# A change to a kernel

A Trainium2 kernel in raw Bass. Each change is traced through the code before it is run; then its result is given, and at the end why.

## The inputs

The reference program's inputs, by name, type and shape:

~~~text
x: float32 [4096, 128]
adj: float32 [4096, 4096]
L0_gnn_W1: float32 [128, 128]
L0_gnn_b1: float32 [128]
L0_gnn_W2: float32 [128, 128]
L0_gnn_b2: float32 [128]
L1_gnn_ff0_w: float32 [2, 128, 128]
L1_gnn_ff1_w: float32 [2, 128, 128]
L1_gnn_attn_w: float32 [2, 256]
L1_gnn_g1: float32 [128]
L1_gnn_b1: float32 [128]
L1_gnn_g2: float32 [128]
L1_gnn_b2: float32 [128]
~~~

## The kernel

This version passes the check below. Parts that the changes do not touch are left out, as marked.

~~~python
from contextlib import ExitStack
import concourse.bass as bass
from concourse import mybir
F32 = mybir.dt.float32
BF16 = mybir.dt.bfloat16
U8 = mybir.dt.uint8
I32 = mybir.dt.int32
ALU = mybir.AluOpType
ACT = mybir.ActivationFunctionType
AX_X = mybir.AxisListType.X
P = 128
GW = 512
BPG = GW // P
WIDE = 1024
JB = 2
RING = 4
SLOPE = 0.01
WINDOW = 48.0
LN_EPS = 1e-5
TINY = 1e-30
class Count:
    def __init__(self, turn, step, start):
        self.turn, self.step, self.start = turn, step, start
    def __mul__(self, by):
        return Count(self.turn, self.step * by, self.start * by)
    def __add__(self, more):
        return Count(self.turn, self.step, self.start + more)
    def __sub__(self, less):
        return self + -less
def at_turn(count):
    if isinstance(count, Count):
        assert count.start >= 0, count.start
        return count.turn * count.step + count.start
    return count
def bcast(column, n):
    return column.unsqueeze(2).broadcast_to([column.shape[0], column.shape[1], n])
def build(nc, t, out):
    N, C = t["x"].shape
    K = t["ff0"].shape[0]
    B = N // P
    NG = N // GW
    NI = B // RING
    SN = 2
    G = N // WIDE
    GB = WIDE // P
    NC = B // JB
    TS = 4
    assert C == P and K == 2 and RING == BPG and NI > 3 and NG == 8 and G == 4 and NC == 16
    mask_dram = nc.dram_tensor("mask", [B, P, N], U8).ap()
    s_dram = nc.dram_tensor("s_src", [K, N], F32).ap()
    ctx = ExitStack()
    with ctx:
        block_scope = ctx
        def sb(name, shape, dtype, scope=None):
            return (scope or block_scope).enter_context(nc.sbuf_tensor(name, shape, dtype))
        def sem(name):
            return block_scope.enter_context(nc.semaphore(name))
        W = sb("W", [P, 4, B, C], F32)
        Z0, X1, Z1, ACC = range(4)
# ... lines 60 to 68 left out
        mixed = sb("mixed", [P, K, 2 * C + 1], F32)
# ... lines 70 to 73 left out
        y_bias = sb("y_bias", [P, K, C], F32)
        half = sb("half", [P, B], F32)
# ... lines 76 to 97 left out
        factor = sb("factor", [P, B], F32)
# ... lines 99 to 105 left out
        rs = sb("rs", [P, GB], F32)
        fin_bn = sb("fin_bn", [P, GB, 6], F32)
        fin_mv = sb("fin_mv", [P, GB, 2], F32)
        fin_scale = sb("fin_scale", [P, GB], F32)
        fin_shift = sb("fin_shift", [P, GB], F32)
# ... lines 111 to 135 left out
        T = sb("T", [P, TS, JB, WIDE], F32)
        mring = sb("mring", [P, TS, JB, WIDE], U8)
        Yw = sb("Yw", [P, B, C], F32)
        Rrow = sb("Rrow", [P, 2, WIDE], F32)
        A = sb("A", [P, B, 2 * C + 1], F32)
        numS = sb("numS", [P, WIDE], F32)
        mix = sb("mix", [P, GB, 2, C], F32)
        squares = sb("squares", [P, GB, C], F32)
        final = sb("final", [P, GB, C], F32)
        ps = ctx.enter_context(nc.psum_tensor("ps", [P, 8, GW], F32))
        def sems(names):
            return [sem(name) for name in names.split()]
        x_loaded = [sem(f"x_loaded{k}") for k in range(NG)]
# ... lines 149 to 170 left out
        row_in, row_capped, row_ready, relu_made, t_made, chunk_done = sems(
            "row_in row_capped row_ready relu_made t_made chunk_done")
        ref_step, drop_ready, factor_ready, kept = sems("ref_step drop_ready factor_ready kept")
        num_copied, fold_done, fold_read, inv_ready, att_made, squared, rs_step, rs_ready = sems(
            "num_copied fold_done fold_read inv_ready att_made squared rs_step rs_ready")
        y_scaled, y_ready, exp_y_ready, elu_low, elu_ready, sum_ready = sems(
            "y_scaled y_ready exp_y_ready elu_low elu_ready sum_ready")
        fin_stats, fin_moments, fin_step, fin_scaled, fin_shifted, out_ready, stored = sems(
            "fin_stats fin_moments fin_step fin_scaled fin_shifted out_ready stored")
        act_gate, dve_gate, pool_gate, sp_gate = sems("act_gate dve_gate pool_gate sp_gate")
        adj_rows = t["adj"].rearrange("(b p) n -> b p n", p=P)
        adj_cols = t["adjT"].rearrange("(b p) n -> b p n", p=P)
        out_v = out.rearrange("(b p) c -> p b c", p=P)
        def block_of(tensor, b):
            return tensor[:, bass.ds(b, 1), :].rearrange("p o n -> p (o n)")
        def row_of(tensor, g):
            return tensor[:, bass.ds(g * GW, GW)]
        def bank(g):
            return ps[:, bass.ds(g, 1), :].rearrange("p o n -> p (o n)")
        def dram_block(tensor, b):
            return tensor[bass.ds(b, 1), :, :].rearrange("o p n -> (o p) n")
        def group(k):
            return slice(k * BPG, (k + 1) * BPG)
        def cols(k, n=P):
            return slice(k * n, (k + 1) * n)
        FIRST = [(w1[:, :], t["W1"]), (b1bc[:, :], t["b1"].partition_broadcast(P)),
                 (b2bc[:, :], t["b2"].partition_broadcast(P))]
        CONSTS = [
# ... lines 199 to 205 left out
        ALL_CONSTS = 16 * len(CONSTS)
        ALL_FIRST = 16 * len(FIRST)
        ROW_CREDIT, COL_CREDIT = 2, RING
        STORE_CREDIT = 16
        MASK_CREDIT = B + COL_CREDIT
        AHEAD = LATE = 2
        ROUNDS = NI - 2
        FIRST_TURNS = [(u, B - RING + u) for u in range(RING)] + [(u, u) for u in range(AHEAD)]
        LAG = 2
        ROW_FROM = [max(0, b - LAG + 1) for b in range(B)]
        MAX_PASSES = 1 << 12
        STATS, MOMENTS, SHIFT = 1, 2, 3
        TURN = SHIFT + 1
        ZR = B // 2
        Z_EARLY = 8
        PHASE = NC
        def more_passes(eng):
            eng.wait_ge(npass_ready, 1)
            return eng.value_load(npass[0:1, 0:1], min_val=0, max_val=MAX_PASSES)
        def head_slice(tensor, h):
            return tensor[:, bass.ds(h, 1), :].rearrange("p o n -> p (o n)")
        def blocks_of(k, part=None):
            lo = k * GB + (0 if part is None else part * BPG)
            return slice(lo, lo + (GB if part is None else BPG))
        def half_of(part):
            return slice(part * BPG, (part + 1) * BPG)
        def mixed_half(part, which):
            return mix[:, half_of(part), bass.ds(which, 1), :].rearrange("p b o c -> p b (o c)")
        def plane(which, blocks):
            return W[:, bass.ds(which, 1), blocks, :].rearrange("p o b c -> p (o b) c")
        block = ctx.enter_context(nc.Block())
        @block.sync
        def _(sp):
            sp.wait_ge(x_loaded[NG // 2], 16)
            for b in range(B):
                u, lo = b % RING, ROW_FROM[b] * P
                sp.wait_ge(rowsum_done, b + 1)
                sp.dma_start(rowbuf[:, u % 2, lo:], adj_rows[b, :, lo:]).then_inc(row_loaded[u % 2], 16)
                sp.wait_ge(pe_block, b + 1)
                if b >= RING:
                    sp.wait_ge(colacc_done, b - RING + 1)
                sp.dma_start(colbuf[:, u, :], adj_cols[b, :, :]).then_inc(col_loaded[u], 16)
            sp.wait_ge(colacc_done, B - LAG)
            for u in range(AHEAD):
                sp.wait_ge(rowsum_done, B + ROW_CREDIT)
                sp.dma_start(rowbuf[:, u, :], dram_block(adj_cols, u)).then_inc(row_loaded[u], 16)
            def reload(u, b, turn):
                sp.wait_ge(pe_block, turn + (1 + MASK_CREDIT))
                sp.wait_ge(mask_made, turn + (1 + MASK_CREDIT))
                sp.dma_start(colbuf[:, u, :], dram_block(adj_cols, b)).then_inc(col_loaded[u], 16)
            for u in range(RING):
                reload(u, AHEAD + u, u)
# ... lines 258 to 262 left out
            def source_row(h, g):
                sp.dma_start(Rrow[:, g % 2, :], s_dram[bass.ds(h, 1), cols(g, WIDE)].rearrange("o n -> (o n)").partition_broadcast(P))\
                    .then_inc(row_in, 16)
            def store(f, k):
                sp.wait_ge(out_ready, at_turn(f + 1))
                sp.dma_start(out_v[:, blocks_of(k), :], final[:, :, :]).then_inc(stored, 16)
            def phase(q, g, next_h, f):
                for c in range(NC):
                    sp.wait_ge(t_made, at_turn(q * (G * NC) + (g * NC + c + 1)))
                    sp.dma_start(mring[:, c % TS, :, :],
                                 mask_dram[cols(c, JB), :, cols(g, WIDE)].rearrange("b p n -> p b n"))\
                        .then_inc(mask_loaded[c % TS], 16)
                    if c == 6:
                        if not (isinstance(q, int) and g == 0):
                            sp.wait_ge(relu_made, at_turn(q * (G * NC) + g * NC))
                        source_row(next_h, (g + 1) % G)
                    if c == NC - 1 and f is not None:
                        store(f, (g - 2) % G)
            sp.wait_ge(agg_done, 2 * NG)
            for s in range(SN):
                sp.wait_ge(mask_stored[s], 16 * (B // SN) + STORE_CREDIT)
            sp.sem_inc(stored, 16)
            sp.wait_ge(s_stored, 16)
            source_row(0, 0)
            n = None
            for g in range(G):
                if g == G - 1:
                    more = more_passes(sp)
                phase(0, g, 0 if g < G - 1 else (more == 0), None)
            with sp.Fori(0, more * 2 + 1) as turn:
                q = Count(turn, 1, 1)
                for g in range(G):
                    phase(q, g, (turn >= more) if g < G - 1 else (turn + 1 >= more), q * G + (g - G))
            last_phase = Count(more, 2 * G, 2 * G - 1)
            store(last_phase - 3, G - 2)
            store(last_phase - 2, G - 1)
            sp.wait_ge(stored, at_turn(last_phase * 16))
            sp.sem_inc(sp_gate, 1)
        @block.gpsimd
        def _(pool):
            pool.memset(ident[:, :], 0.0).then_inc(ident_ready, 1)
            pool.memset(half[:, :], -0.5).then_inc(ident_ready, 1)
            pool.wait_ge(ident_ready, 2)
            pool.affine_select(out=ident[:, :], in_=ident[:, :], compare_op=ALU.not_equal, fill=1.0, base=0,
                               pattern=[[-1, P]], channel_multiplier=1).then_inc(ident_ready, 1)
            pool.wait_ge(ident_ready, 3)
            pool.tensor_copy(ident_u8[:, :], ident[:, :]).then_inc(ident_ready, 1)
            pool.memset(keeps[:, 0:1], 1.0).then_inc(consts_ready, 1)
            pool.memset(keeps[:, 1:2], 0.0).then_inc(consts_ready, 1)
            pool.memset(mixed[:, :, 2 * C:2 * C + 1], 1.0 / C).then_inc(consts_ready, 1)
            pool.wait_ge(first_loaded, ALL_FIRST)
            for k in range(NG):
# ... lines 315 to 329 left out
            def pstep(instruction):
                done[0] += 1
                instruction.then_inc(pool_step, 1)
                pool.wait_ge(pool_step, done[0])
            for k in range(NG):
                pool.wait_ge(moments_ready, k + 1)
                pstep(pool.tensor_scalar(rstd[:, group(k)], mv[:, group(k), 1], LN_EPS, 1.0, ALU.add, ALU.mult))
                pool.tensor_tensor(rstd[:, group(k)], rstd[:, group(k)], half[:, group(k)], ALU.pow).then_inc(scale_ready, 1)
                pool.wait_ge(scale_ready, k + 1)
                r = r2[:, group(k)]
                pstep(pool.tensor_tensor(r, rstd[:, group(k)], rstd[:, group(k)], ALU.mult))
                pstep(pool.tensor_tensor(r, r, mv[:, group(k), 1], ALU.mult))
                pstep(pool.tensor_scalar(r, r, LN_EPS, 1.0, ALU.add, ALU.mult))
                pool.tensor_tensor(r, r, half[:, group(k)], ALU.pow).then_inc(r2_ready, 1)
            pool.wait_ge(span_ready, 1)
            pool.partition_all_reduce(top[:, :], span[:, :], P, bass.bass_isa.ReduceOp.max).then_inc(top_ready, 1)
            def row_scale(m, part):
                u = m * 2 + part
                pool.wait_ge(squared, at_turn(u + 1))
                pool.sem_inc(pool_gate, 1)
                pool.tensor_scalar(rs[:, half_of(part)], sumsq[:, half_of(part)], 1.0 / C, LN_EPS, ALU.mult, ALU.add)\
                    .then_inc(rs_step, 1)
                pool.wait_ge(rs_step, at_turn(u + 1))
                pool.tensor_tensor(rs[:, half_of(part)], rs[:, half_of(part)], half[:, 0:BPG], ALU.pow).then_inc(rs_ready, 1)
            def final_scale(f):
                pool.wait_ge(fin_moments, at_turn(f + 1))
                pool.sem_inc(pool_gate, 1)
                pool.tensor_scalar(fin_scale[:, :], fin_mv[:, :, 1], LN_EPS, 1.0, ALU.add, ALU.mult).then_inc(fin_step, 1)
                pool.wait_ge(fin_step, at_turn(f + 1))
                pool.tensor_tensor(fin_scale[:, :], fin_scale[:, :], half[:, 0:GB], ALU.pow).then_inc(fin_scaled, 1)
            for g in range(1, G):
                for part in range(2):
# ... lines 362 to 364 left out
                q = Count(turn, 1, 1)
                for g in range(G):
                    final_scale(q * G + (g - G))
                    for part in range(2):
                        row_scale(q * G + (g - 1), part)
            last_phase = Count(more, 2 * G, 2 * G - 1)
            final_scale(last_phase - 3)
            for part in range(2):
                row_scale(last_phase, part)
            final_scale(last_phase - 2)
        @block.scalar
        def _(act):
            for dst, src in FIRST:
                act.dma_start(dst, src).then_inc(first_loaded, 16)
            for k in range(NG):
                act.dma_start(x1[:, group(k), :], t["x"].rearrange("(b p) c -> p b c", p=P)[:, group(k), :])\
                    .then_inc(x_loaded[k], 16)
            for s in range(SN):
                act.sem_inc(mask_stored[s], STORE_CREDIT)
            for i in range(NG + 1):
                k = i
                if k < NG:
                    act.wait_ge(xT_done, k + 1)
                    act.activation(xT0[:, cols(k, GW)], ps[:, k, :], ACT.Copy).then_inc(xT_ready, 1)
                k = i - 1
                if k >= 0:
# ... lines 391 to 395 left out
            for b in range(B):
                act.wait_ge(row_loaded[b % 2], 16 * (b // 2 + 1))
                row = rowbuf[:, b % 2, ROW_FROM[b] * P:]
                act.activation(row, row, ACT.Copy, accum_out=rowpart[:, b % 2:b % 2 + 1]).then_inc(rowsum_done, 1)
                act.wait_ge(deg_ready, b + 1)
                act.activation(small[:, 3:4], small[:, 1:2], ACT.Sqrt).then_inc(root_ready, 1)
# ... lines 402 to 407 left out
            for head in range(K):
                at = (1 - head) * C
                act.activation(mixed[:, head, at:at + C], ps[:, 0, cols(head)], ACT.Copy).then_inc(weights_read, 1)
            act.activation(wa[:, :], ps[:, 0, K * C:K * (C + 2)], ACT.Copy).then_inc(weights_read, 1)
            act.wait_ge(g_ready, NG)
            def supply(turn, u, b, tile):
                act.wait_ge(pe_block, turn + (MASK_CREDIT - 1))
                act.activation(stat[:, u, :], block_of(xw_g, b), ACT.Copy).then_inc(g_copied, 1)
                act.wait_ge(mask_made, turn + (1 + MASK_CREDIT))
                act.dma_start(dram_block(mask_dram, b), mtile[:, tile, :]).then_inc(mask_stored[tile], 16)
# ... lines 418 to 441 left out
            def read_z(r):
                act.wait_ge(z_done, r + 1)
                act.activation(W[:, Z0:Z1 + 1:2, 2 * r:2 * r + 2, :],
                               ps[:, 4 + r % 4, :].rearrange("p (b h c) -> p h b c", b=2, h=K), ACT.Copy).then_inc(z_read, 1)
# ... lines 446 to 451 left out
            def turn_weights(q):
                if not isinstance(q, int):
                    act.wait_ge(relu_made, at_turn(q * (G * NC)))
                act.wait_ge(below_ready, at_turn(q + 1))
                act.activation(ratio[:, :], below[:, :], ACT.Exp, scale=1.0 - SLOPE)
                act.activation(weight[:, :], below[:, :], ACT.Exp, scale=SLOPE).then_inc(exp_ready, 1)
                act.wait_ge(exp_ready, at_turn(q + 1))
            def exp_row(ph, slot):
                act.wait_ge(row_capped, at_turn(ph + 1))
                act.activation(Rrow[:, slot, :], Rrow[:, slot, :], ACT.Exp, scale=1.0 - SLOPE).then_inc(row_ready, 1)
            def relus(q, g, c):
                at = q * (G * NC) + (g * NC + c)
                act.wait_ge(chunk_done, at_turn(at + 1))
                if c == 0:
                    act.wait_ge(row_ready, at_turn(q * G + (g + 1)))
                for j in range(JB):
                    last = act.activation(T[:, c % TS, j, :], Rrow[:, g % 2, :], ACT.Relu,
                                          scale=ratio[:, c * JB + j:c * JB + j + 1], bias=small[:, 8:9])
                last.then_inc(relu_made, 1)
            def exp_factor(q, g):
                act.wait_ge(drop_ready, at_turn(q * G + (g - G + 1)))
                act.activation(factor[:, blocks_of(g)], drop[:, :], ACT.Exp).then_inc(factor_ready, 1)
            def copy_sums(m, k):
                act.wait_ge(chunk_done, at_turn(m * NC + (NC + TS)))
                if not (isinstance(m, int) and m == 0):
                    act.wait_ge(fold_done, at_turn(m * 2))
                lo = (k % 2) * 2
                act.activation(numS[:, :], ps[:, lo:lo + 2, :].rearrange("p a n -> p (a n)"), ACT.Copy).then_inc(num_copied, 1)
            def square(m, h, part):
                u = m * 2 + part
                act.wait_ge(att_made, at_turn(u + 1))
                act.sem_inc(act_gate, 1)
                for i in range(part * BPG, (part + 1) * BPG):
                    last = act.activation(squares[:, i, :], mix[:, i, bass.ds(1 - h, 1), :].rearrange("p o c -> p (o c)"),
                                          ACT.Square, accum_out=sumsq[:, i:i + 1])
                last.then_inc(squared, 1)
            def scale_y(m, h, part):
                u = m * 2 + part
                act.wait_ge(rs_ready, at_turn(u + 1))
                act.sem_inc(act_gate, 1)
                for i in range(part * BPG, (part + 1) * BPG):
                    last = act.activation(mix[:, i, bass.ds(1 - h, 1), :].rearrange("p o c -> p (o c)"),
                                          mix[:, i, bass.ds(h, 1), :].rearrange("p o c -> p (o c)"),
                                          ACT.Copy, scale=rs[:, i:i + 1])
                last.then_inc(y_scaled, 1)
            def exp_y(m, h, part):
                u = m * 2 + part
                act.wait_ge(y_ready, at_turn(u + 1))
                act.sem_inc(act_gate, 1)
                act.activation(mixed_half(part, h), mixed_half(part, 1 - h), ACT.Exp, scale=float(K)).then_inc(exp_y_ready, 1)
            def final_rows(f, k, dst, part):
                if part == 0:
                    act.wait_ge(fin_shifted, at_turn(f + 1))
                    act.wait_ge(stored, at_turn(f * 16 + 16))
                    act.sem_inc(act_gate, 1)
                for i in range(part * BPG, (part + 1) * BPG):
                    last = act.activation(final[:, i, :], W[:, bass.ds(dst, 1), k * GB + i, :].rearrange("p o c -> p (o c)"),
                                          ACT.Identity, scale=fin_scale[:, i:i + 1], bias=fin_shift[:, i:i + 1])
                if part == 1:
                    last.then_inc(out_ready, 1)
            def ending(s, m, h, k, finish):
                if s == 4:
                    copy_sums(m, k)
                if s in (11, 15):
                    square(m, h, (s - 11) // 4)
                if s in (12, 16):
                    scale_y(m, h, (s - 12) // 4)
                if s in (14, 18):
                    exp_y(m, h, (s - 14) // 4)
                if s in (25, 26) and finish:
                    final_rows(m - 2, k, ACC - 3 * h, s - 25)
# ... lines 523 to 540 left out
                        relus(q, g, c)
                        if c == 8:
                            exp_factor(q, g)
                        if c == 13:
                            exp_row(q * G + (g + 1), (g + 1) % 2)
                        for back in (2, 1):
                            h = (turn >= more) if g >= back else (turn > more)
                            ending(c + PHASE * (back - 1), q * G + (g - back), h, (g - back) % G, True)
            last_phase = Count(more, 2 * G, 2 * G - 1)
            for s in range(2 * PHASE):
                if s < PHASE:
                    ending(s + PHASE, last_phase - 1, 1, G - 2, True)
                ending(s, last_phase, 1, G - 1, True)
        @block.vector
        def _(v):
            v.sem_inc(rowsum_done, ROW_CREDIT)
            v.sem_inc(mask_made, MASK_CREDIT)
            v.sem_inc(t_made, TS)
            v.memset(zeros[:, :], 0.0).then_inc(zeros_ready, 1)
            v.memset(small[:, 8:9], -1.0).then_inc(zeros_ready, 1)
            v.wait_ge(ident_ready, 4)
            DS = 7
            def add_columns(b):
                lo, u = (b + LAG) * P, b % RING
                if b == 0:
                    v.wait_ge(xw_done, NG)
                    v.tensor_copy(colacc[:, lo:], colbuf[:, u, lo:]).then_inc(colacc_done, 1)
                else:
                    v.wait_ge(colacc_done, b)
                    v.tensor_tensor(colacc[:, lo:], colacc[:, lo:], colbuf[:, u, lo:], ALU.add).then_inc(colacc_done, 1)
# ... lines 571 to 638 left out
            def add_self(block, b):
                own = block[:, bass.ds(b * P, P)]
                v.tensor_tensor(own, own, ident[:, :], ALU.add).then_inc(own_ready, 1)
            def make_mask(turn, block, b, tile, stored):
                v.wait_ge(mask_stored[tile], stored)
                v.tensor_scalar(mtile[:, tile, :], block, 0.0, None, ALU.is_gt).then_inc(tile_step, 1)
                v.wait_ge(tile_step, turn + 1)
                own = mtile[:, tile, bass.ds(b * P, P)]
                v.tensor_tensor(own, own, ident_u8[:, :], ALU.max).then_inc(mask_made, 1)
# ... lines 648 to 665 left out
            def stats(k):
                v.wait_ge(rows_ready, k + 1)
                for b in range(k * BPG, (k + 1) * BPG):
                    last = v.bn_stats(bn[:, b, :], x1[:, b, :])
                last.then_inc(stats_ready, 1)
            def moments(k):
                v.wait_ge(stats_ready, k + 1)
                for b in range(k * BPG, (k + 1) * BPG):
                    last = v.bn_aggr(mv[:, b, :], bn[:, b, :])
                last.then_inc(moments_ready, 1)
# ... lines 676 to 708 left out
            def set_window(q, h):
                v.tensor_scalar(gref[:, LO:LO + 1], gref[:, CUR:CUR + 1], -WINDOW, None, ALU.add).then_inc(gref_step, 1)
                v.tensor_scalar(below[:, :], head_slice(st, 2 + h), gref[:, CUR:CUR + 1], 0.0, ALU.subtract, ALU.min)\
                    .then_inc(below_ready, 1)
            def set_inside(q, h, stage):
                if stage == 0:
                    v.tensor_scalar(inside[:, :], head_slice(st, 2 + h), gref[:, CUR:CUR + 1], None, ALU.is_le)\
                        .then_inc(inside_step, 1)
                else:
                    v.wait_ge(inside_step, at_turn(q * 2 + 1))
                    v.wait_ge(gref_step, at_turn(q * 2 + 2))
                    v.scalar_tensor_tensor(out=inside[:, :], in0=head_slice(st, 2 + h), scalar=gref[:, LO:LO + 1],
                                           in1=inside[:, :], op0=ALU.is_gt, op1=ALU.mult).then_inc(inside_step, 1)
            def cap_row(ph, slot):
                v.wait_ge(row_in, at_turn(ph * 16 + 16))
                v.tensor_scalar(Rrow[:, slot, :], Rrow[:, slot, :], gref[:, CUR:CUR + 1], WINDOW, ALU.add, ALU.min)\
                    .then_inc(row_capped, 1)
            def weigh_weights(q):
                v.wait_ge(exp_ready, at_turn(q + 1))
                v.wait_ge(inside_step, at_turn(q * 2 + 2))
                v.tensor_tensor(weight[:, :], weight[:, :], inside[:, :], ALU.mult).then_inc(weigh_step, 1)
                v.wait_ge(weigh_step, at_turn(q * 2 + 1))
                v.tensor_tensor(r2w[:, :], weight[:, :], r2[:, :], ALU.mult).then_inc(weigh_step, 1)
                v.wait_ge(weigh_step, at_turn(q * 2 + 2))
            def weigh(q, c):
                if not isinstance(q, int):
                    v.wait_ge(chunk_done, at_turn(q * (G * NC) + (c + 1 + TS - NC)))
                for b in range(c * JB, (c + 1) * JB):
                    last = v.tensor_scalar(Yw[:, b, :], x1[:, b, :], r2w[:, b:b + 1], weight[:, b:b + 1],
                                           ALU.mult, ALU.add)
                last.then_inc(yw_ready, 1)
            def mask(q, g, c):
                at = q * (G * NC) + (g * NC + c)
                v.wait_ge(mask_loaded[c % TS], at_turn(q * (G * NC // TS * 16) + (g * (NC // TS) + c // TS + 1) * 16))
                v.wait_ge(relu_made, at_turn(at + 1))
                tile = T[:, c % TS, :, :].rearrange("p b n -> p (b n)")
                v.scalar_tensor_tensor(out=tile, in0=tile, scalar=1.0,
                                       in1=mring[:, c % TS, :, :].rearrange("p b n -> p (b n)"),
                                       op0=ALU.add, op1=ALU.mult).then_inc(t_made, 1)
            def cap_sources(h, g):
                s_src = st[:, bass.ds(h, 1), blocks_of(g)].rearrange("p o b -> p (o b)")
                v.tensor_scalar(capped[:, :], s_src, gref[:, CUR:CUR + 1], WINDOW, ALU.add, ALU.min).then_inc(ref_step, 1)
            def log_scale(h, g):
                s_src = st[:, bass.ds(h, 1), blocks_of(g)].rearrange("p o b -> p (o b)")
                v.scalar_tensor_tensor(out=log_part[:, :], in0=capped[:, :], scalar=SLOPE - 1.0, in1=s_src,
                                       op0=ALU.mult, op1=ALU.add).then_inc(ref_step, 1)
            def first_reference(g, s):
                if s == 0:
                    cap_sources(0, g)
                if s == 1:
                    v.wait_ge(ref_step, at_turn(g * 2 + 1))
                    log_scale(0, g)
                if s == 2:
                    v.wait_ge(ref_step, at_turn(g * 2 + 2))
                    v.tensor_scalar(ref[:, blocks_of(g)], log_part[:, :], gref[:, CUR:CUR + 1], None, ALU.add)
# ... lines 764 to 780 left out
                    v.wait_ge(ref_step, at_turn(at + 4))
                    v.tensor_tensor(drop[:, :], drop[:, :], has_sum[:, :], ALU.mult).then_inc(drop_ready, 1)
                if s == 4:
                    v.wait_ge(drop_ready, at_turn(q * G + (g - G + 1)))
                    v.scalar_tensor_tensor(out=own, in0=log_part[:, :], scalar=gref[:, CUR:CUR + 1], in1=drop[:, :],
                                           op0=ALU.add, op1=ALU.subtract)
                if s == 5:
                    kept_sums = A[:, blocks_of(g), :].rearrange("p b c -> p (b c)")
                    v.tensor_scalar(kept_sums, kept_sums, keeps[:, bass.ds(new_head, 1)], None, ALU.mult).then_inc(kept, 1)
            def take_sums(m, k, part, first_pass):
                u = m * 2 + part
                v.wait_ge(fold_done, at_turn(u + 1))
                blocks = blocks_of(k, part)
                if first_pass:
                    v.tensor_copy(A[:, blocks, :], ps[:, 4:4 + BPG, 0:2 * C + 1]).then_inc(fold_read, 1)
                else:
                    if part == 0:
                        v.wait_ge(factor_ready, at_turn(m - (G - 2)))
                        v.wait_ge(kept, at_turn(m - (G - 2)))
                    for i, b in enumerate(range(k * GB + part * BPG, k * GB + (part + 1) * BPG)):
                        last = v.scalar_tensor_tensor(out=A[:, b, :], in0=ps[:, 4 + i, 0:2 * C + 1], scalar=factor[:, b:b + 1],
                                                      in1=A[:, b, :], op0=ALU.mult, op1=ALU.add)
                    last.then_inc(fold_read, 1)
            def mix_rows(m, h, k, part):
                u = m * 2 + part
                v.wait_ge(fold_read, at_turn(u + 1))
                v.reciprocal(inv[:, half_of(part)], A[:, blocks_of(k, part), 2 * C]).then_inc(inv_ready, 1)
                v.wait_ge(inv_ready, at_turn(u + 1))
                v.sem_inc(dve_gate, 1)
                for i in range(part * BPG, (part + 1) * BPG):
                    b = k * GB + i
                    last = v.scalar_tensor_tensor(out=mix[:, i, :, :], in0=A[:, b, 0:2 * C].rearrange("p (o c) -> p o c", o=2),
                                                  scalar=inv[:, i:i + 1], in1=W[:, bass.ds(h, 2), b, :],
                                                  op0=ALU.mult, op1=ALU.add)
                last.then_inc(att_made, 1)
            def add_bias(m, h, part):
                u = m * 2 + part
                v.wait_ge(y_scaled, at_turn(u + 1))
                v.sem_inc(dve_gate, 1)
                y = mixed_half(part, 1 - h)
                v.tensor_tensor(y, y, head_slice(y_bias, h).unsqueeze(1).broadcast_to([P, BPG, C]), ALU.add).then_inc(y_ready, 1)
            def elu(m, h, k, part, stage):
                u = m * 2 + part
                e = mixed_half(part, h)
                if stage == 0:
                    v.wait_ge(exp_y_ready, at_turn(u + 1))
                    v.sem_inc(dve_gate, 1)
                    v.tensor_scalar(e, e, 1.0, 1.0 / K, ALU.min, ALU.mult).then_inc(elu_low, 1)
                elif stage == 1:
                    v.wait_ge(elu_low, at_turn(u + 1))
                    v.sem_inc(dve_gate, 1)
                    v.scalar_tensor_tensor(out=e, in0=e, scalar=-1.0 / K, in1=mixed_half(part, 1 - h),
                                           op0=ALU.add, op1=ALU.max).then_inc(elu_ready, 1)
                else:
                    v.wait_ge(elu_ready, at_turn(u + 1))
                    v.sem_inc(dve_gate, 1)
                    blocks = blocks_of(k, part)
                    v.tensor_tensor(plane(ACC - 3 * h, blocks), plane(X1 + 2 * h, blocks), e, ALU.add).then_inc(sum_ready, 1)
            def final_stats(m, h, k, part):
                f = m - 2
                v.wait_ge(sum_ready, at_turn(m * 2 + part + 1))
                v.sem_inc(dve_gate, 1)
                for i in range(part * BPG, (part + 1) * BPG):
                    last = v.bn_stats(fin_bn[:, i, :], W[:, bass.ds(ACC - 3 * h, 1), k * GB + i, :].rearrange("p o c -> p (o c)"))
                last.then_inc(fin_stats, 1)
            def final_moments(f):
                v.wait_ge(fin_stats, at_turn(f * 2 + 2))
                v.sem_inc(dve_gate, 1)
                for i in range(GB):
                    last = v.bn_aggr(fin_mv[:, i, :], fin_bn[:, i, :])
                last.then_inc(fin_moments, 1)
            def final_shift(f):
                v.wait_ge(fin_scaled, at_turn(f + 1))
                v.scalar_tensor_tensor(out=fin_shift[:, :], in0=fin_mv[:, :, 0], scalar=-1.0, in1=fin_scale[:, :],
                                       op0=ALU.mult, op1=ALU.mult).then_inc(fin_shifted, 1)
            def ending(s, m, h, k, first_pass, finish):
                if s in (7, 11):
                    take_sums(m, k, (s - 7) // 4, first_pass)
                if s in (8, 12):
                    mix_rows(m, h, k, (s - 8) // 4)
                if s in (13, 17):
                    add_bias(m, h, (s - 13) // 4)
                for stage in range(3):
                    if s in (15 + stage, 19 + stage):
                        elu(m, h, k, (s - 15 - stage) // 4, stage)
                if finish:
                    if s in (20, 22):
                        final_stats(m, h, k, (s - 20) // 2)
                    if s == 23:
                        final_moments(m - 2)
                    if s == 24:
                        final_shift(m - 2)
# ... lines 873 to 882 left out
            for g in range(G):
                if g == G - 1:
                    more = more_passes(v)
                for c in range(NC):
# ... lines 887 to 903 left out
                    if g == 2 and c == 5:
                        v.memset(A[:, blocks_of(G - 1), :], 0.0).then_inc(kept, 1)
                        v.memset(factor[:, blocks_of(G - 1)], 1.0).then_inc(factor_ready, 1)
                    for back in (2, 1):
                        if g >= back:
                            ending(c + PHASE * (back - 1), g - back, 0, g - back, True, False)
                    if g == G - 1:
                        if c == 9:
                            v.tensor_copy(gref[:, CUR:CUR + 1], gref[:, bass.ds(more == 0, 1)]).then_inc(gref_step, 1)
                        if c == 10:
                            v.wait_ge(gref_step, 3)
# ... lines 915 to 921 left out
            with v.Fori(0, more * 2 + 1) as turn:
# ... lines 923 to 925 left out
                for g in range(G):
                    for c in range(NC):
# ... lines 928 to 934 left out
                        if g == G - 1:
                            if c == 9:
                                v.tensor_copy(gref[:, CUR:CUR + 1], gref[:, bass.ds(turn + 1 == more, 1)]).then_inc(gref_step, 1)
                            if c == 10:
                                v.wait_ge(gref_step, at_turn(q * 2 + 3))
                                set_window(q + 1, turn + 1 >= more)
                            if c in (10, 11):
                                set_inside(q + 1, turn + 1 >= more, c - 10)
                            if c == 12:
                                cap_row(q * G + G, 0)
                        elif c == 12:
                            cap_row(q * G + (g + 1), (g + 1) % 2)
            last_phase = Count(more, 2 * G, 2 * G - 1)
            for s in range(2 * PHASE):
                if s < PHASE:
                    ending(s + PHASE, last_phase - 1, 1, G - 2, False, True)
                ending(s, last_phase, 1, G - 1, False, True)
        @block.tensor
        def _(pe):
            def multiply(*args, **kw):
                return pe.matmul(*args, skip_group_check=True, **kw)
            def zero_banks(start, stop, k):
                return multiply(ps[:, k, :], zeros[:, 0:P], zeros[:, :], start=start, stop=stop)
            def aggregate(u, blocks):
                for k in range(NG):
                    last = multiply(ps[:, k, :], stat[:, u, :], blocks[:, u, cols(k, GW)], start=False, stop=False)
                return last
            def add_bias(own, u):
                return multiply(own, b1bc[:, :], diag[:, u, :], start=False, stop=False)
            def times_w2(k):
                pe.wait_ge(hT_ready, k + 1)
                for ib in range(BPG):
                    last = multiply(ps[:, k, cols(ib)], hT[:, k % SN, cols(ib)], w2[:, :], start=True, stop=True)
                last.then_inc(hw_done, 1)
# ... lines 969 to 989 left out
            with pe.Fori(0, NI - 1) as i:
                for u in range(RING):
                    pe.wait_ge(col_loaded[u], i * 16 + 16)
                    pe.wait_ge(stat_ready, i * RING + (u + 1))
                    aggregate(u, colbuf)
                    add_bias(ps[:, bass.ds(i, 1), cols(u)].rearrange("p o n -> p (o n)"), u).then_inc(pe_block, 1)
            for u in range(RING):
                pe.wait_ge(col_loaded[u], NI * 16)
# ... lines 998 to 1074 left out
            def multiply_z(r):
                if r >= 4:
                    pe.wait_ge(z_read, r - 3)
                for i in range(2):
                    last = multiply(ps[:, 4 + r % 4, cols(i, 2 * C)], x1T[:, cols(2 * r + i)],
                                    gff[:, :, :].rearrange("p k c -> p (k c)"), start=True, stop=True)
                last.then_inc(z_done, 1)
# ... lines 1082 to 1086 left out
            last.then_inc(mix_done, 1)
            def chunk(q, g, c):
                pe.wait_ge(t_made, at_turn(q * (G * NC) + (g * NC + c + TS + 1)))
                if g == 0:
                    pe.wait_ge(yw_ready, at_turn(q * NC + (c + 1)))
                if c == 0:
                    if not isinstance(q, int) or g >= 2:
                        pe.wait_ge(num_copied, at_turn(q * G + (g - 1)))
                    elif g == 1:
                        pe.wait_ge(mix_ready, K)
                for j in range(JB):
                    for part in range(2):
                        last = multiply(ps[:, (g % 2) * 2 + part, :], Yw[:, c * JB + j, :], T[:, c % TS, j, cols(part, GW)],
                                        start=c == 0 and j == 0, stop=c == NC - 1 and j == JB - 1)
                last.then_inc(chunk_done, 1)
            def fold_sums(m, h, part):
                u = m * 2 + part
                if part == 0:
                    pe.wait_ge(num_copied, at_turn(m + 1))
                if not (isinstance(u, int) and u == 0):
                    pe.wait_ge(fold_read, at_turn(u))
                else:
                    pe.wait_ge(z_read, ZR)
                for ib in range(BPG):
                    last = multiply(ps[:, 4 + ib, 0:2 * C + 1], numS[:, cols(part * BPG + ib)],
                                    mixed[:, bass.ds(h, 1), :].rearrange("p o c -> p (o c)"), start=True, stop=True)
                last.then_inc(fold_done, 1)
            def ending(s, m, h):
                if s in (2, 6):
                    fold_sums(m, h, (s - 2) // 4)
# ... lines 1117 to 1119 left out
                    if g == 0 and c < ZR - Z_EARLY:
                        multiply_z(Z_EARLY + c)
                    if g >= 1:
                        ending(c, g - 1, 0)
            more = more_passes(pe)
            with pe.Fori(0, more * 2 + 1) as turn:
                q = Count(turn, 1, 1)
                for g in range(G):
                    for c in range(NC):
                        chunk(q, g, c)
                        ending(c, q * G + (g - 1), (turn >= more) if g >= 1 else (turn > more))
            last_phase = Count(more, 2 * G, 2 * G - 1)
            for s in range(PHASE):
                ending(s, last_phase, 1)
_INS = ["x", "adj", "adjT", "W1", "b1", "W2", "b2", "ff0", "ff0T", "ff1T", "attnT",
        "ln1_g", "ln1_b", "ln2_g", "ln2_b"]
def kernel(x, adj, L0_gnn_W1, L0_gnn_b1, L0_gnn_W2, L0_gnn_b2, L1_gnn_ff0_w, L1_gnn_ff1_w, L1_gnn_attn_w,
           L1_gnn_g1, L1_gnn_b1, L1_gnn_g2, L1_gnn_b2):
    import numpy as np
    from concourse import bacc
    from concourse.bass_utils import run_bass_kernel_spmd
    ff0, ff1, attn = np.asarray(L1_gnn_ff0_w), np.asarray(L1_gnn_ff1_w), np.asarray(L1_gnn_attn_w)
    heads, c = ff0.shape[0], ff0.shape[1]
    given = {
        "x": x, "adj": adj, "adjT": np.asarray(adj).T,
        "W1": L0_gnn_W1, "b1": L0_gnn_b1, "W2": L0_gnn_W2, "b2": L0_gnn_b2,
        "ff0": ff0, "ff0T": ff0.transpose(0, 2, 1), "ff1T": ff1.transpose(0, 2, 1),
        "attnT": attn.reshape(heads, 2, c).transpose(2, 0, 1),
        "ln1_g": L1_gnn_g1, "ln1_b": L1_gnn_b1, "ln2_g": L1_gnn_g2, "ln2_b": L1_gnn_b2,
    }
    arrays = {name: np.ascontiguousarray(given[name]) for name in _INS}
    nc = bacc.Bacc("TRN2", target_bir_lowering=False, num_devices=1)
    t = {name: nc.dram_tensor(f"in_{name}", arrays[name].shape, F32, kind="ExternalInput").ap() for name in _INS}
    out = nc.dram_tensor("out", arrays["x"].shape, F32, kind="ExternalOutput").ap()
    build(nc, t, out)
    r = run_bass_kernel_spmd(nc, [{f"in_{name}": a for name, a in arrays.items()}], core_ids=[0])
    return r.results[0]["out"]
~~~

## The check

Each version is built for the chip and then run in the instruction-level simulator with its race detector on. The run must end, and the outputs must be finite and agree with the reference within bounds. A version can fail by a data race, a semaphore race, a deadlock, NaN or inf, wrong values, a read of memory that it has not written, or a refusal by the build. The simulator fills memory that was never written with NaN and refuses most reads of bytes that still belong to an earlier tile.

## Change 1, to the kernel above

~~~diff
--- before.py
+++ after.py
@@ -178,6 +178,8 @@
         fin_stats, fin_moments, fin_step, fin_scaled, fin_shifted, out_ready, stored = sems(
             "fin_stats fin_moments fin_step fin_scaled fin_shifted out_ready stored")
         act_gate, dve_gate, pool_gate, sp_gate = sems("act_gate dve_gate pool_gate sp_gate")
+        half_done, tail_copied, tail_stats, tail_moments, tail_step, tail_scaled, tail_shifted, tail_ready = sems(
+            "half_done tail_copied tail_stats tail_moments tail_step tail_scaled tail_shifted tail_ready")
         adj_rows = t["adj"].rearrange("(b p) n -> b p n", p=P)
         adj_cols = t["adjT"].rearrange("(b p) n -> b p n", p=P)
         out_v = out.rearrange("(b p) c -> p b c", p=P)
@@ -231,6 +233,9 @@
             return slice(part * BPG, (part + 1) * BPG)
         def mixed_half(part, which):
             return mix[:, half_of(part), bass.ds(which, 1), :].rearrange("p b o c -> p b (o c)")
+        tail_rows = numS[:, :].rearrange("p (b c) -> p b c", c=C)
+        TAIL_BANK = [4, 0]
+        SPLIT = NC - TS
         def plane(which, blocks):
             return W[:, bass.ds(which, 1), blocks, :].rearrange("p o b c -> p (o b) c")
         block = ctx.enter_context(nc.Block())
@@ -295,8 +300,10 @@
                     phase(q, g, (turn >= more) if g < G - 1 else (turn + 1 >= more), q * G + (g - G))
             last_phase = Count(more, 2 * G, 2 * G - 1)
             store(last_phase - 3, G - 2)
-            store(last_phase - 2, G - 1)
-            sp.wait_ge(stored, at_turn(last_phase * 16))
+            for part in range(2):
+                sp.wait_ge(tail_ready, part + 1)
+                sp.dma_start(out_v[:, blocks_of(G - 1, part), :], tail_rows[:, half_of(part), :]).then_inc(stored, 16)
+            sp.wait_ge(stored, at_turn((last_phase + 1) * 16))
             sp.sem_inc(sp_gate, 1)
         @block.gpsimd
         def _(pool):
@@ -371,7 +378,15 @@
             final_scale(last_phase - 3)
             for part in range(2):
                 row_scale(last_phase, part)
-            final_scale(last_phase - 2)
+            for part in range(2):
+                own = fin_scale[:, half_of(part)]
+                pool.wait_ge(tail_moments, part + 1)
+                if part == 0:
+                    pool.wait_ge(out_ready, at_turn(last_phase - 2))
+                    pool.sem_inc(pool_gate, 1)
+                pool.tensor_scalar(own, fin_mv[:, half_of(part), 1], LN_EPS, 1.0, ALU.add, ALU.mult).then_inc(tail_step, 1)
+                pool.wait_ge(tail_step, part + 1)
+                pool.tensor_tensor(own, own, half[:, 0:BPG], ALU.pow).then_inc(tail_scaled, 1)
         @block.scalar
         def _(act):
             for dst, src in FIRST:
@@ -547,10 +562,31 @@
                             h = (turn >= more) if g >= back else (turn > more)
                             ending(c + PHASE * (back - 1), q * G + (g - back), h, (g - back) % G, True)
             last_phase = Count(more, 2 * G, 2 * G - 1)
-            for s in range(2 * PHASE):
-                if s < PHASE:
-                    ending(s + PHASE, last_phase - 1, 1, G - 2, True)
-                ending(s, last_phase, 1, G - 1, True)
+            previous = last_phase - 1
+            def copy_half(part):
+                if part == 0:
+                    act.wait_ge(half_done, at_turn(Count(more, 2, 1)))
+                    act.wait_ge(fold_done, at_turn(last_phase * 2))
+                    act.sem_inc(act_gate, 1)
+                else:
+                    act.wait_ge(chunk_done, at_turn(last_phase * NC + (NC + TS)))
+                act.activation(numS[:, cols(part, GW)], ps[:, 2 + part, :], ACT.Copy).then_inc(tail_copied, 1)
+            scale_y(previous, 1, 1)
+            exp_y(previous, 1, 1)
+            copy_half(0)
+            for part in range(2):
+                final_rows(previous - 2, G - 2, ACC - 3, part)
+            copy_half(1)
+            for part in range(2):
+                square(last_phase, 1, part)
+            for part in range(2):
+                exp_y(last_phase, 1, part)
+            for part in range(2):
+                act.wait_ge(tail_shifted, part + 1)
+                for i in range(part * BPG, (part + 1) * BPG):
+                    last = act.activation(tail_rows[:, i, :], W[:, Z0, (G - 1) * GB + i, :],
+                                          ACT.Identity, scale=fin_scale[:, i:i + 1], bias=fin_shift[:, i:i + 1])
+                last.then_inc(tail_ready, 1)
         @block.vector
         def _(v):
             v.sem_inc(rowsum_done, ROW_CREDIT)
@@ -787,7 +823,7 @@
                 if s == 5:
                     kept_sums = A[:, blocks_of(g), :].rearrange("p b c -> p (b c)")
                     v.tensor_scalar(kept_sums, kept_sums, keeps[:, bass.ds(new_head, 1)], None, ALU.mult).then_inc(kept, 1)
-            def take_sums(m, k, part, first_pass):
+            def take_sums(m, k, part, first_pass, bank=4):
                 u = m * 2 + part
                 v.wait_ge(fold_done, at_turn(u + 1))
                 blocks = blocks_of(k, part)
@@ -798,7 +834,7 @@
                         v.wait_ge(factor_ready, at_turn(m - (G - 2)))
                         v.wait_ge(kept, at_turn(m - (G - 2)))
                     for i, b in enumerate(range(k * GB + part * BPG, k * GB + (part + 1) * BPG)):
-                        last = v.scalar_tensor_tensor(out=A[:, b, :], in0=ps[:, 4 + i, 0:2 * C + 1], scalar=factor[:, b:b + 1],
+                        last = v.scalar_tensor_tensor(out=A[:, b, :], in0=ps[:, bank + i, 0:2 * C + 1], scalar=factor[:, b:b + 1],
                                                       in1=A[:, b, :], op0=ALU.mult, op1=ALU.add)
                     last.then_inc(fold_read, 1)
             def mix_rows(m, h, k, part):
@@ -945,10 +981,48 @@
                         elif c == 12:
                             cap_row(q * G + (g + 1), (g + 1) % 2)
             last_phase = Count(more, 2 * G, 2 * G - 1)
-            for s in range(2 * PHASE):
-                if s < PHASE:
-                    ending(s + PHASE, last_phase - 1, 1, G - 2, False, True)
-                ending(s, last_phase, 1, G - 1, False, True)
+            previous = last_phase - 1
+            def tail_y(part):
+                u = last_phase * 2 + part
+                v.wait_ge(rs_ready, at_turn(u + 1))
+                v.sem_inc(dve_gate, 1)
+                for i in range(part * BPG, (part + 1) * BPG):
+                    last = v.scalar_tensor_tensor(out=mix[:, i, 0, :], in0=mix[:, i, 1, :], scalar=rs[:, i:i + 1],
+                                                  in1=y_bias[:, 1, :], op0=ALU.mult, op1=ALU.add)
+                last.then_inc(y_ready, 1)
+            def tail_norm(part):
+                v.wait_ge(sum_ready, at_turn(last_phase * 2 + part + 1))
+                v.sem_inc(dve_gate, 1)
+                for i in range(part * BPG, (part + 1) * BPG):
+                    last = v.bn_stats(fin_bn[:, i, :], W[:, Z0, (G - 1) * GB + i, :])
+                last.then_inc(tail_stats, 1)
+                v.wait_ge(tail_stats, part + 1)
+                for i in range(part * BPG, (part + 1) * BPG):
+                    last = v.bn_aggr(fin_mv[:, i, :], fin_bn[:, i, :])
+                last.then_inc(tail_moments, 1)
+            def tail_shift(part):
+                v.wait_ge(tail_scaled, part + 1)
+                v.scalar_tensor_tensor(out=fin_shift[:, half_of(part)], in0=fin_mv[:, half_of(part), 0], scalar=-1.0,
+                                       in1=fin_scale[:, half_of(part)], op0=ALU.mult, op1=ALU.mult).then_inc(tail_shifted, 1)
+            add_bias(previous, 1, 1)
+            elu(previous, 1, G - 2, 0, 2)
+            for stage in range(3):
+                elu(previous, 1, G - 2, 1, stage)
+            for part in range(2):
+                final_stats(previous, 1, G - 2, part)
+            final_moments(previous - 2)
+            take_sums(last_phase, G - 1, 0, False)
+            final_shift(previous - 2)
+            mix_rows(last_phase, 1, G - 1, 0)
+            take_sums(last_phase, G - 1, 1, False, TAIL_BANK[1])
+            mix_rows(last_phase, 1, G - 1, 1)
+            for part in range(2):
+                tail_y(part)
+                for stage in range(3):
+                    elu(last_phase, 1, G - 1, part, stage)
+                tail_norm(part)
+            for part in range(2):
+                tail_shift(part)
         @block.tensor
         def _(pe):
             def multiply(*args, **kw):
@@ -1099,6 +1173,16 @@
                         last = multiply(ps[:, (g % 2) * 2 + part, :], Yw[:, c * JB + j, :], T[:, c % TS, j, cols(part, GW)],
                                         start=c == 0 and j == 0, stop=c == NC - 1 and j == JB - 1)
                 last.then_inc(chunk_done, 1)
+            def chunk_half(q, g, c, part):
+                if part == 0:
+                    pe.wait_ge(t_made, at_turn(q * (G * NC) + (g * NC + c + TS + 1)))
+                for j in range(JB):
+                    last = multiply(ps[:, (g % 2) * 2 + part, :], Yw[:, c * JB + j, :], T[:, c % TS, j, cols(part, GW)],
+                                    start=False, stop=c == NC - 1 and j == JB - 1)
+                if part == 1:
+                    last.then_inc(chunk_done, 1)
+                elif c == NC - 1:
+                    last.then_inc(half_done, 1)
             def fold_sums(m, h, part):
                 u = m * 2 + part
                 if part == 0:
@@ -1126,11 +1210,22 @@
                 q = Count(turn, 1, 1)
                 for g in range(G):
                     for c in range(NC):
-                        chunk(q, g, c)
+                        if g == G - 1 and c >= SPLIT:
+                            chunk_half(q, g, c, 0)
+                        else:
+                            chunk(q, g, c)
                         ending(c, q * G + (g - 1), (turn >= more) if g >= 1 else (turn > more))
+                for c in range(SPLIT, NC):
+                    chunk_half(q, G - 1, c, 1)
             last_phase = Count(more, 2 * G, 2 * G - 1)
-            for s in range(PHASE):
-                ending(s, last_phase, 1)
+            for part in range(2):
+                pe.wait_ge(tail_copied, part + 1)
+                if part == 0:
+                    pe.wait_ge(fold_read, at_turn(last_phase * 2))
+                for ib in range(BPG):
+                    last = multiply(ps[:, TAIL_BANK[part] + ib, 0:2 * C + 1], numS[:, cols(part * BPG + ib)],
+                                    mixed[:, 1, :], start=True, stop=True)
+                last.then_inc(fold_done, 1)
 _INS = ["x", "adj", "adjT", "W1", "b1", "W2", "b2", "ff0", "ff0T", "ff1T", "attnT",
         "ln1_g", "ln1_b", "ln2_g", "ln2_b"]
 def kernel(x, adj, L0_gnn_W1, L0_gnn_b1, L0_gnn_W2, L0_gnn_b2, L1_gnn_ff0_w, L1_gnn_ff1_w, L1_gnn_attn_w,
~~~

### Trace

1. Hunks in order.
 - Eight semaphores are added: `half_done`, `tail_copied`, `tail_stats`, `tail_moments`, `tail_step`, `tail_scaled`, `tail_shifted`, `tail_ready`.
 - `tail_rows` views `numS` as [P, 8, 128]; `TAIL_BANK = [4, 0]`; `SPLIT` = 16 - 4 = 12.
 - sync: the last store becomes two half stores from `tail_rows`; the final wait becomes `(last_phase + 1) * 16`.
 - gpsimd: `final_scale(last_phase - 2)` becomes two half steps on `fin_scale`.
 - scalar: the tail loop over `ending` is unrolled by hand, with `copy_half`, no `scale_y` for the last phase, and tail rows.
 - vector: `take_sums` gains `bank`; the tail loop is unrolled by hand with `tail_y`, `tail_norm`, `tail_shift`.
 - tensor: `chunk_half` for g = 3, c >= 12 in every turn of the Fori; the last folds go to banks 4-7 and 0-3.

2. Does splitting chunks 12..15 starve the T ring? `relus` waits `chunk_done >= at + 1`. `copy_sums` waits `m * NC + (NC + TS)`, so the semaphore carries a credit of TS = 4. For c = 12..15 the relus need chunks 8..11, which are whole. Part 0 of 12..15 waits `t_made`, which needs only those relus, and part 1 follows in PE order. The next turn's c = 0 relu needs chunk 12, counted by its part 1. Four held slots fit a ring of four, so the split closes.

3. PSUM in the split. With g = 3 the banks are (3 % 2) * 2 = 2 and 3. `copy_half(0)` reads bank 2 after `half_done >= 2*more + 1`. The loop runs `more * 2 + 1` turns with one increment each, from the c = 15 part 0 matmul. PE is then writing only bank 3. The Trainium skill's PSUM page states that different banks do not collide and that matmuls complete in program order, so the read is safe.

4. `numS` and the fold banks. `copy_half(0)` waits `fold_done >= last_phase * 2`, so every earlier fold has read `numS`. PE's tail part 0 waits `tail_copied >= 1` and `fold_read >= last_phase * 2`, then writes banks 4-7. Part 1 waits `tail_copied >= 2`, which covers the reads of banks 2 and 3. Banks 0 and 1 were copied by `copy_sums` of phase `last_phase - 1`, and PE waited that `num_copied` before folding that phase. `take_sums(..., TAIL_BANK[1])` reads banks 0..3 after `fold_done >= last_phase*2 + 2`. Closed.

5. Store count. An initial 16, then f = 0..last-3 gives (last - 2) * 16, then two halves give 32. The sum is (last + 1) * 16, equal to the new wait.

6. Scalar unrolling. The old tail ran `ending(s + 16, previous)`. On scalar the steps at 16 or above are `scale_y` part 1 (16), `exp_y` part 1 (18) and `final_rows` (25, 26). All are present: `scale_y(previous, 1, 1)`, `exp_y(previous, 1, 1)`, and `final_rows(previous - 2, G - 2, ACC - 3, part)`. For the last phase, `square` and `exp_y` remain, and `scale_y` with `add_bias` is replaced by `tail_y`, which increments `y_ready`. Nothing is missing here.

7. Vector unrolling, done the same way. The steps of `ending` are 7, 11 `take_sums`; 8, 12 `mix_rows`; 13, 17 `add_bias`; and `if s in (15 + stage, 19 + stage)` for `elu`. So part 0 has stage 0 at s = 15, stage 1 at 16, stage 2 at 17; part 1 has 19, 20, 21. Then come 20, 22 `final_stats`, 23 `final_moments`, 24 `final_shift`.
 Steps below 16 of `previous` belong to the loop and steps from 16 up to the old tail, whose first call was `ending(0 + PHASE, last_phase - 1, ...)` with PHASE = 16. The Fori's vector call to `ending` is left out, but no hunk touches it, and the old tail's first step for `previous` was s = 16.
 The list to replace is therefore: elu(0, stage 1) at 16; add_bias(1) and elu(0, stage 2) at 17; elu(1, 0) at 19; elu(1, 1) and final_stats(0) at 20; elu(1, 2) at 21; final_stats(1) at 22; moments; shift.
 The new text begins `add_bias(previous, 1, 1)`, `elu(previous, 1, G - 2, 0, 2)`, then the three stages of part 1. Is `elu(previous, 1, G - 2, 0, 1)` present anywhere? It is not.

8. Consequence, with numbers. Take more = 0: last_phase = 7, previous = 6, u = 12 for part 0. `elu_ready` is incremented only in stage 1, once per phase and part. Phases 0..5 in both parts give 12 increments. Stage 2 of phase 6, part 0 does `v.wait_ge(elu_ready, at_turn(u + 1))`, that is 13. The thirteenth increment would have come from the missing stage 1. The next stage 1 in the code, part 1 of phase 6, stands after this wait on the same vector stream. No other engine in the printed text increments `elu_ready`, so vector stops there for ever.
 Could phase 5 supply an extra one? In the loop at g = 3, back = 2 runs s = 16..31 of phase 5, giving its parts 0 and 1 once each; that is already counted. For other values of `more` both sides move by 16 per unit, so the gap of one stays.

9. Effect on the others. `add_bias(previous, 1, 1)` is issued before the stuck wait, so scalar passes `exp_y(previous, 1, 1)` and `copy_half(0)`. It then stops in `final_rows` at `fin_shifted`. Gpsimd stops at `fin_moments` in `final_scale(last_phase - 3)`. PE stops at `tail_copied >= 2`, and sync at `out_ready`. Nothing can release vector.

10. Remaining places, briefly. `tail_y` writes plane 0 of `mix` from plane 1 with `rs`; its inputs are ordered by `rs_ready`. Writing `fin_mv` in `tail_norm` after `final_shift` is ordered by the chain `fin_shifted`, `square`, `squared`, `rs_ready`. `fin_scale` is rewritten only after `out_ready >= last_phase - 2`. Scalar's write of `tail_rows` over `numS` follows `tail_shifted`, which vector issues after waiting for both folds. All close, but lie beyond the hang.

11. Weighing. One fault is found and it is certain on every schedule: the hand-unrolled vector tail drops stage 1 of the ELU for part 0 of the phase before last, and stage 2 waits for its increment. No race was found in the parts that run before it. The forecast is that the run stops with vector on `elu_ready` and never ends.

Verdict before the run: it deadlocks (chance of passing: 3 in 100).

### Result

The version deadlocked.

~~~text
DeadlockException: Deadlock detected!
simulate(): machine quiescent with 21 timeline(s) still parked — deadlock:
  Core 0: DVE waits for an instruction of its own.
  The program has branches, so an instruction said to be still to come may never run.
  Core 0: DVE is stuck at I-6154 (EventSemaphore, just before kernel.py:874): elu_ready (Sem208) is 12 and must be >= 13. DVE I-6161 (TensorScalarPtr, kernel.py:868) would add 1, but comes 5 instructions after this wait, on the same engine; 2 more instructions would add to it.
  Core 0: SP is stuck at I-768 (DMACopy, kernel.py:273): out_ready (Sem215) is 4 and must be >= 5. ACT I-2913 (Activation, kernel.py:523) would add 1, but comes 9 instructions after I-8023, where ACT is stuck.
  Core 0: PE is stuck at I-7907 (Matmult, kernel.py:1029): tail_copied (Sem222) is 1 and must be >= 2. ACT I-2917 (Activation, kernel.py:573) would add 1, but comes 11 instructions after I-8023, where ACT is stuck.
  Core 0: PL is stuck at I-1142 (EventSemaphore, just before kernel.py:364): fin_moments (Sem211) is 4 and must be >= 5. DVE I-6188 (BNStatsAggregate, kernel.py:886) would add 1, but comes 27 instr
~~~

## Trying a fix

Steps 7 and 8 found this: DVE is stuck with `elu_ready` at 12, needing 13, and I-6161, part 1's stage 1, comes 5 instructions after the wait. The repair must restore `elu(previous, 1, G - 2, 0, 1)`, at its old place before `add_bias`.

~~~diff
--- before.py
+++ after.py
@@ -1005,4 +1005,5 @@
                 v.scalar_tensor_tensor(out=fin_shift[:, half_of(part)], in0=fin_mv[:, half_of(part), 0], scalar=-1.0,
                                        in1=fin_scale[:, half_of(part)], op0=ALU.mult, op1=ALU.mult).then_inc(tail_shifted, 1)
+            elu(previous, 1, G - 2, 0, 1)
             add_bias(previous, 1, 1)
             elu(previous, 1, G - 2, 0, 2)
~~~

Stage 1 waits for `elu_low` at 13, which stage 0 at step 15 of the likely unchanged loop call supplies, and it brings `elu_ready` to 13, so stage 2 passes. Later counts shift back to one stage per phase and part. The risk is a race in the tail that never ran: `fin_mv`, `mix`, `numS` and banks 0 to 3 are reused there, but each reuse traces to a wait. Chance of passing: 88 in 100.

The patched version passed the check.

The run confirms that the dropped call was the fault: it returns both the count and the `ALU.max` step, so the patch cures it, gives up none of the change and adds no extra order. In the forecast "the tail that never ran" is too broad: `tail_copied` at 1 shows that `copy_half(0)` had run. Stage 0 in the loop rested on a left-out line. The patched version was not run on a chip.

## Why change 1 failed

An engine cannot pass a wait that is still short of its count when the only increments left to come follow it in its own stream; the code and the message give this rule. Before the change the loop over `ending(s + PHASE, last_phase - 1, ...)` issued stage 1 at s = 16, ahead of stage 2. On a chip the version would hang too: the Trainium skill's page on hangs lists an unsatisfiable set of semaphore waits as a usual cause (not run).

The trace in hindsight. The forecast was right. Step 7 decided it, by listing the old tail's steps from s = 16 and matching each against the new calls; step 8's arithmetic is what the message prints. Step 9's stops for PE, sync and gpsimd hold as well.

Step 7 partly rested on a left-out line, the vector call to `ending` in the loop, and said so. The patched version bears out its reading that stage 0 of phase 6 ran in the loop, since the added stage 1 waits on `elu_low` and no stage 0 was added. In step 2, "needs only those relus" leaves out `mask_loaded`, for which `mask` waits as well; that load is issued after an earlier `t_made`, so the conclusion of the step still holds.

To carry over. When a scheduled loop over step numbers is unrolled by hand, list every step that the old range reached, per stage and part, and match each against a call or the code meant to replace it. Where a part's stages straddle the loop's last step and the tail's first, one is easily dropped along with its increment.
